# A change to a kernel

A Trainium2 kernel in raw Bass. Each change is traced through the code before it is run; then its result is given, and at the end why.

## The inputs

From the reference program:

~~~python
kernel_name = 'mk_audio_tower_d2_tok_audfeat1024_r4_a8d014'
~~~

The reference program's inputs, by name, type and shape:

~~~text
x: float32 [64, 32, 125]
L0_tok_W: float32 [256, 512]
L0_attn_W_qkv: float32 [256, 4096]
L0_attn_W_out: float32 [2048, 256]
L0_ffn_router_w: float32 [256, 8]
L0_ffn_w1: float32 [8, 256, 704]
L0_ffn_v1: float32 [8, 256, 704]
L0_ffn_w2: float32 [8, 704, 256]
L0_ffn_bias: float32 [256]
L1_attn_w_attn: float32 [256, 768]
L1_attn_b_attn: float32 [768]
L1_attn_la_attn: float32 [256, 16]
L1_attn_lb_attn: float32 [16, 768]
L1_attn_w_proj: float32 [256, 256]
L1_attn_b_proj: float32 [256]
L1_attn_la_proj: float32 [256, 16]
L1_attn_lb_proj: float32 [16, 256]
L1_attn_kv_scale: float32 []
L1_attn_kv_zero_point: float32 []
L1_ffn_W1: float32 [1024, 256]
L1_ffn_b1: float32 [1024]
L1_ffn_W2: float32 [256, 1024]
L1_ffn_b2: float32 [256]
~~~

## The kernel

This version passes the check below. Parts that the changes do not touch are left out, as marked.

~~~python
from contextlib import ExitStack
import concourse.bass as bass
from concourse import mybir
F32 = mybir.dt.float32
BF16 = mybir.dt.bfloat16
I32 = mybir.dt.int32
U32 = mybir.dt.uint32
ALU = mybir.AluOpType
ACT = mybir.ActivationFunctionType
AX = mybir.AxisListType
RMAX = bass.bass_isa.ReduceOp.max
P = 128
B, S, D = 64, 15, 256
T = B * S
NC = 2
TC = T // NC
GRP = 4 * S
NG = T // GRP
GC = NG // NC
GP = 64
NT = T // 120
DK = D // P
KT_TOK = 512 // P
NPAIR = 8
HD0 = 64
NE, F = 8, 704
WE_COLS = DK * 2 * F + 6 * D
W2_AT = DK * 2 * F
EPS = 1e-5
MAGIC = 1.5 * 2.0 ** 23
TOPK = 2
NH1, HD1 = 16, 16
NU = NT // 2
LORA, LORA_SCALE = 16, 2.0
H1 = 1024
HM = H1 // P
NSLOT = (TOPK * T) // P + NE - 1
FH = F // 2
TT = 120
LOGITS_LESS, CHOSEN = 2, 12
def build(nc, a, out, stop=9):
    ctx = ExitStack()
    with ctx:
        def sb(name, shape, dt=F32):
            return ctx.enter_context(nc.sbuf_tensor(name, shape, dt))
        def sem(name):
            return ctx.enter_context(nc.semaphore(name))
        ps = ctx.enter_context(nc.psum_tensor("ps", [P, 8, 512], F32))
# ... lines 49 to 52 left out
        ident = sb("ident", [P, P])
        mean_w = sb("mean_w", [P, P])
        eps = sb("eps", [P, 1])
        rstd = sb("rstd", [TT, NC, 4])
# ... lines 57 to 59 left out
        def cut(n0, n):
            return arena[:, n0:n0 + n]
        QT_AT, KT_AT, PT_AT, V_AT, OT_AT, S_AT = 0, 1920, 2880, 3840, 5888, 7808
        MASK_AT, WQKV_AT, WOUT_AT = 9856, 10816, 11840
# ... lines 64 to 78 left out
        hs = nc.dram_tensor("hs", (T, D), F32, kind="Internal").ap()
        ys = nc.dram_tensor("ys", (TOPK * T + NSLOT * P, D), F32, kind="Internal").ap()
# ... lines 81 to 89 left out
        def small(n0, n, rows=TT):
            return arena[0:rows, 6528 + n0:6528 + n0 + n]
# ... lines 92 to 117 left out
        ROUTE_COLS = TT + 2 * NE * NE + NSLOT + TOPK * NT + P
        route_const = cut(7808, ROUTE_COLS)[0:TT]
        dump_row = cut(7808 + ROUTE_COLS, NSLOT)
        before = route_const[:, 0:TT]
# ... lines 122 to 136 left out
        def lay(n0, n):
            return wide[:, n0:n0 + n]
# ... lines 139 to 151 left out
        w_down_q = lay(33280, 1024).bitcast(BF16).rearrange("p (k n) -> p k n", k=HM)
        stat1 = cut(3840, 384).rearrange("p (u s n) -> p u s n", u=NU, s=3)
        b_q = lay(34304, 2)
        q_stat = lay(34496, 64)
# ... lines 156 to 182 left out
        turned_to_slots, rows_in_set, rows_out_set, experts_set = (
            sem("turned_to_slots"), sem("rows_in_set"), sem("rows_out_set"), sem("experts_set"))
# ... lines 185 to 192 left out
        late_zeroed = sem("late_zeroed")
        proj1_done, qk1_copied, k1_step, k1_set = (
            sem("proj1_done"), sem("qk1_copied"), sem("k1_step"), sem("k1_set"))
        v1_done, v1_biased, v1_step, v1_copied = sem("v1_done"), sem("v1_biased"), sem("v1_step"), sem("v1_copied")
        inv_set = sem("inv_set")
        s1_done, s1_masked, s1_max, s1_less = sem("s1_done"), sem("s1_masked"), sem("s1_max"), sem("s1_less")
        s1_less_pool, prob1_last = sem("s1_less_pool"), sem("prob1_last")
        exp1_done, sum1_done, rec1_done, prob1_set = sem("exp1_done"), sem("sum1_done"), sem("rec1_done"), sem("prob1_set")
        t1_done, pt1_copied, pv1_done, ot1_copied = sem("t1_done"), sem("pt1_copied"), sem("pv1_done"), sem("ot1_copied")
# ... lines 202 to 209 left out
        def less1(u):
            return (s1_less_pool, u) if u in (1, 2) else (s1_less, 1 if u == 0 else 2)
        def bank(b, n=TC):
            return ps[:, b, 0:n]
        def ln_pe(pe, l, c, wait_h):
            wait_h(pe, c)
            if l == 0 and c == 0:
                pe.wait_ge(ones_set, 3)
            for k in range(DK):
                mm = pe.matmul(bank(4 + c), mean_w[:, :], h[:, k, c * TC:(c + 1) * TC],
                               start=(k == 0), stop=(k == DK - 1))
            mm.then_inc(ln_mean, 1)
        def ln_pe_var(pe, l, c):
            pe.wait_ge(ln_sq_set, 2 * l + c + 1)
            for t in range(4):
                for k in range(DK):
                    mm = pe.matmul(ps[0:TT, 6 + c, t:t + 1], ln_sq[:, c, k, t * TT:(t + 1) * TT], mean_w[:, 0:1],
                                   start=(k == 0), stop=(k == DK - 1))
            mm.then_inc(ln_var, 1)
        def ln_pe_spread(pe, l, c):
            if l == 0 and c == 0:
                pe.wait_ge(ident_in, 16)
            pe.wait_ge(ln_rs_set, 2 * l + c + 1)
            for t in range(4):
                mm = pe.matmul(ps[:, 6 + c, t * TT:(t + 1) * TT], rstd[:, c, t:t + 1].broadcast_to([TT, P]),
                               ident[0:TT, 0:TT], start=True, stop=True)
            mm.then_inc(ln_spread, 1)
        def ln_dve_center(dve, l, c, wait_h):
            wait_h(dve, c)
            dve.wait_ge(ln_mean, 2 * l + c + 1)
            dve.tensor_tensor(ln_xc[:, c, :, :], h[:, :, c * TC:(c + 1) * TC],
                              bank(4 + c).unsqueeze(1).broadcast_to([P, DK, TC]), ALU.subtract).then_inc(ln_xc_set, 1)
        def ln_dve_invert(dve, l, c):
            dve.wait_ge(ln_sd_set, 2 * l + c + 1)
            dve.reciprocal(rstd[:, c, :], rstd[:, c, :]).then_inc(ln_rs_set, 1)
        def ln_dve_scale(dve, l, c):
            dve.wait_ge(ln_spread, 2 * l + c + 1)
            if l == 0 and c == 0:
                dve.wait_ge(hn_zeroed, 1)
            for k in range(DK):
                norm_out = (hn_dense[:, k, c * TC:(c + 1) * TC].rearrange("p (g t) -> p g t", g=GC) if l % 2
                            else hn[:, k, c * GC:(c + 1) * GC, 0:GRP])
                i = dve.tensor_tensor(norm_out,
                                      ln_xc[:, c, k, :].rearrange("p (g t) -> p g t", g=GC),
                                      bank(6 + c).rearrange("p (g t) -> p g t", g=GC), ALU.mult)
            i.then_inc(hn_set, 1)
        def ln_act_square(act, l, c):
            act.wait_ge(ln_xc_set, 2 * l + c + 1)
            act.activation(ln_sq[:, c, :, :], ln_xc[:, c, :, :], ACT.Square).then_inc(ln_sq_set, 1)
        def ln_act_sqrt(act, l, c):
            act.wait_ge(ln_var, 2 * l + c + 1)
            act.activation(rstd[:, c, :], ps[0:TT, 6 + c, 0:4], ACT.Sqrt, bias=eps[0:TT, 0:1]).then_inc(ln_sd_set, 1)
        def added(n, m):
            return DK * NC + DK * n + m + 1
        def h_after_tok(eng, c):
            eng.wait_ge(h_added, DK * (c + 1))
        def h_after_att0(eng, c):
            eng.wait_ge(h_added, added(2 * (NPAIR - 1) + c, DK - 1))
        def h_after_moe(eng, c):
            eng.wait_ge(h_moe, DK * (c + 1))
        def h_after_att1(eng, c):
            eng.wait_ge(h_att1, DK * (c + 1))
        tables = iter(range(12))
        def load_table(act, function):
            n = next(tables)
            act.activation(probe[:, n:n + 1], eps[0:1, :], function)
# ... lines 276 to 289 left out
            def next_out_weights(i):
                sp.wait_ge(wo_done, 4 * i)
                sp.dma_start(w_out, a["w_out"][i]).then_inc(wout_in, 16)
            def next_weights(i):
                sp.wait_ge(qk_done, 6 * i)
                sp.dma_start(w_qkv, a["w_qkv"][i]).then_inc(wqkv_in, 16)
# ... lines 296 to 332 left out
        def _(pe):
# ... lines 334 to 346 left out
            def project_qk(i, c, first, banks):
                if c == 0:
                    pe.wait_ge(wqkv_in, 16 * i + 16)
                for n in range(3):
                    if not (first and c == 0 and n < 2):
                        if c == 0 or n == 2:
                            pe.wait_ge(qk_copied, 6 * i + 3 * c + n - 1)
                        else:
                            pe.wait_ge(v_copied[n], i + 1)
                    col = (n + 2) % 3 * P
# ... lines 357 to 360 left out
            def scores(i, c, first):
                pe.wait_ge(qk_copied, 6 * i + 3 * c + 3)
                for b in range(2):
                    if not (first and c == 0):
                        pe.wait_ge(s_masked, 4 * i + 2 * c - 1 + b)
                    for g in range(4):
                        mm = pe.matmul(ps[0:2 * GRP, 2 + b, g * 120:(g + 1) * 120],
                                       qT[:, c * GC + 4 * b + g, :, :].rearrange("p h q -> p (h q)"),
                                       kB[:, 4 * b + g, :, :].rearrange("p r k -> p (r k)"), start=True, stop=True)
                    mm.then_inc(s_done, 1)
            def values(i):
                for vb in range(2):
                    pe.wait_ge(qk_copied, 6 * i + 2 + vb)
                    for t in range(4):
                        for k in range(DK):
                            mm = pe.matmul(ps[:, 1 - vb, t * P:(t + 1) * P],
                                           hn[:, k, 8 * vb + 2 * t:8 * vb + 2 * t + 2, :],
                                           w_qkv[:, k, 3 * P:4 * P], start=(k == 0), stop=(k == DK - 1))
                    mm.then_inc(v_done, 1)
            def turn_probs(n, c, first=False):
                pe.wait_ge(prob_set, n + 1)
                for b in range(2):
                    if not first:
                        pe.wait_ge(pt_copied, 2 * n - 1 + b)
                        pe.wait_ge(h_added, added(n - 2, b))
                    for g in range(4):
                        mm = pe.transpose(ps[:, 4 + b, g * 120:(g + 1) * 120],
                                          sc[0:120, c, 4 * b + g, :, :], ident[0:120, 0:120])
                    mm.then_inc(t_done, 1)
            def weigh_values(i, n, c, first=False):
                pe.wait_ge(v_copied[c], i + 1)
                for b in range(2):
                    pe.wait_ge(pt_copied, 2 * n + b + 1)
                    if not first:
                        pe.wait_ge(ot_copied, 2 * n - 1 + b)
                    for g in range(4):
                        mm = pe.matmul(ps[:, 6 + b, g * 120:(g + 1) * 120], vB[:, c * GC + 4 * b + g, :],
                                       pT[:, 4 * b + g, :], start=True, stop=True)
                    mm.then_inc(pv_done, 1)
            def project_out(i, n, c, last=False):
                pe.wait_ge(ot_copied, 2 * n + 2)
                if c == 0:
                    pe.wait_ge(wout_in, 16 * i + 16)
                for m in range(DK):
                    if last:
                        pe.wait_ge(qk_copied, 6 * NPAIR)
                    else:
                        pe.wait_ge(pt_copied, 2 * n + 3 + m)
                    for k in range(2):
                        mm = pe.matmul(bank(m if last else 4 + m), w_out[:, k, m * P:(m + 1) * P],
                                       oT[:, k, c * TC:(c + 1) * TC], start=(k == 0), stop=(k == 1))
                    mm.then_inc(wo_done, 1)
            def pair(i, first=False):
                if first:
                    pe.wait_ge(hn_set, 1)
# ... lines 416 to 418 left out
                scores(i, 0, first)
                if not first:
                    project_out(i - 1, 2 * i - 2, 0)
                    weigh_values(i - 1, 2 * i - 1, 1)
                else:
                    pe.wait_ge(hn_set, 2)
                values(i)
                project_qk(i, 1, first, [1, 0, 1])
                turn_probs(2 * i, 0, first)
                scores(i, 1, first)
                if not first:
                    project_out(i - 1, 2 * i - 1, 1)
                weigh_values(i, 2 * i, 0, first)
            pair(0, first=True)
            with pe.Fori(1, NPAIR) as i:
                pair(i)
            turn_probs(2 * NPAIR - 1, 1)
            project_out(NPAIR - 1, 2 * NPAIR - 2, 0)
            weigh_values(NPAIR - 1, 2 * NPAIR - 1, 1)
            project_out(NPAIR - 1, 2 * NPAIR - 1, 1, last=True)
            for c in range(NC):
                ln_pe(pe, 1, c, h_after_att0)
            for c in range(NC):
                ln_pe_var(pe, 1, c)
                ln_pe_spread(pe, 1, c)
            pe.wait_ge(route_in, 32)
            for c in range(NC):
                pe.wait_ge(hn_set, 2 + c + 1)
                for t in range(4 * c, 4 * c + 4):
                    for k in range(DK):
                        mm = pe.matmul(ps[0:TT, 4, t * NE:(t + 1) * NE], hn_dense[:, k, t * TT:(t + 1) * TT],
                                       router[:, k, :], start=(k == 0), stop=(k == DK - 1))
                mm.then_inc(logits_done, 1)
            for t in range(NT):
                for k in range(DK):
                    mm = pe.transpose(ps[0:TT, t // 2, (t % 2) * D + k * P:(t % 2) * D + (k + 1) * P],
                                      hn_dense[:, k, t * TT:(t + 1) * TT], ident[:, :])
                if t % 2:
                    mm.then_inc(rows_turned, 1)
            pe.wait_ge(route_step, CHOSEN)
            pos = ps[0:TT, 5, 0:(NT + 1) * NE].rearrange("p (t e) -> p t e", e=NE)
            pe.matmul(pos, ones[:, :], chosen[:, NT, :].unsqueeze(1).broadcast_to([TT, NT + 1, NE]),
                      start=True, stop=False, skip_group_check=True)
            for t in range(NT):
                pe.matmul(pos[:, t + 1:NT + 1, :], ones[:, :],
                          chosen[:, t, :].unsqueeze(1).broadcast_to([TT, NT - t, NE]),
                          start=False, stop=False, skip_group_check=True)
            mm = pe.matmul(pos, before, chosen, start=False, stop=True, skip_group_check=True)
            mm.then_inc(count_done, 1)
            for i in range(TOPK * NT):
                if i % NT == 0:
                    pe.wait_ge(hot_set, i // NT + 1)
                mm = pe.matmul(ps[:, 6, 0:2 * NSLOT], row_hot[0:TT, i, :],
                               tile_hot[0:TT, i, :, :].rearrange("p w s -> p (w s)"),
                               start=(i == 0), stop=(i == TOPK * NT - 1))
            mm.then_inc(turned_to_slots, 1)
            def turn_rows(u, b):
                pe.wait_ge(x_loaded[b], 16 * u + 16)
                for k in range(DK):
                    mm = pe.transpose(ps[:, 7, k * P:(k + 1) * P], x_in_sb[:, b, k * P:(k + 1) * P], ident[:, :])
                mm.then_inc(x_turned, 1)
            def up(t, b, e, banks):
                for j in banks:
                    for k in range(DK):
                        mm = pe.matmul(bank(j, FH), x_T[:, b, k, :],
                                       experts[:, e, k * 2 * F + j * FH:k * 2 * F + (j + 1) * FH],
                                       start=(k == 0), stop=(k == DK - 1))
                    mm.then_inc(up_done, 1)
            def expert_at(t):
                return pe.value_load(expert_of[0:1, bass.ds(t, 1)], min_val=0, max_val=NE - 1)
            def turn_hidden(t, b, first=False):
                pe.wait_ge(hid_set, 2 * t + 2)
                if not first:
                    pe.wait_ge(hidT_a, t)
                    pe.wait_ge(hidT_b, t)
                for f in range(6):
                    n = min(P, F - f * P)
                    mm = pe.transpose(ps[0:n, 4 + f // 4, (f % 4) * P:(f % 4 + 1) * P],
                                      hid[:, b, f * P:f * P + n], ident[:, :])
                    if f in (3, 5):
                        mm.then_inc(hid_turned, 1)
            def down(t, b, first=False):
                e = expert_at(t)
                pe.wait_ge(hidT_a, t + 1)
                pe.wait_ge(hidT_b, t + 1)
                if first:
                    pe.wait_ge(rows_out_set, 1)
                else:
                    pe.wait_ge(y_copied, t)
                for f in range(6):
                    n = min(P, F - f * P)
                    mm = pe.matmul(bank(6, D), hid_T[0:n, b, f, :],
                                   experts[0:n, e, W2_AT + f * D:W2_AT + (f + 1) * D], start=(f == 0), stop=(f == 5))
                mm.then_inc(down_done, 1)
            def expert_tile(u, b, at=2):
                t = 2 * u + b
                e = expert_at(t)
                pe.wait_ge(x_copied, t + 1)
                if at > 0:
                    pe.wait_ge(gelu_done, 2 * t)
                up(t, b, e, (0, 1))
                if at > 0:
                    turn_hidden(t - 1, 1 - b, at == 1)
                up(t, b, e, (2, 3))
                if at != 3:
                    turn_rows(u + b, 1 - b)
                if at > 0:
                    down(t - 1, 1 - b, at == 1)
            pe.wait_ge(experts_set, 1)
            turn_rows(0, 0)
            expert_tile(0, 0, at=0)
            expert_tile(0, 1, at=1)
            with pe.Fori(1, NSLOT // 2 - 1) as u:
                expert_tile(u, 0)
                expert_tile(u, 1)
            expert_tile(NSLOT // 2 - 1, 0)
            expert_tile(NSLOT // 2 - 1, 1, at=3)
            turn_hidden(NSLOT - 1, 1)
            down(NSLOT - 1, 1)
            pe.wait_ge(att1_in, 48)
            for k in range(DK):
                for n in range(2):
                    pe.matmul(ps[:, 2 * k + n, 0:384], lora_att_a[:, k * P:(k + 1) * P],
                              lora_att_b[:, n * 384:(n + 1) * 384], start=True, stop=True)
                mm = pe.matmul(bank(4 + k, D), lora_proj_a[:, k * P:(k + 1) * P], lora_proj_b, start=True, stop=True)
            mm.then_inc(lora_done, 1)
            pe.wait_ge(lora_added, 1)
            for t in range(NT):
                pe.wait_ge(y_mixed, t + 1)
                for m in range(DK):
                    mm = pe.transpose(ps[:, 2 * (t // 4) + m, (t % 4) * TT:(t % 4 + 1) * TT],
                                      y_got[0:TT, 0, t, m * P:(m + 1) * P], ident[0:TT, 0:TT])
                mm.then_inc(y_turned, 1)
            for c in range(NC):
                ln_pe(pe, 2, c, h_after_moe)
            for c in range(NC):
                ln_pe_var(pe, 2, c)
                ln_pe_spread(pe, 2, c)
            def project_qk1(c):
                pe.wait_ge(hn_set, 4 + c + 1)
                for n in range(4):
                    if c == 1 and n >= 2:
                        pe.wait_ge(qk1_copied, 4 + n - 1)
                    for k in range(DK):
                        mm = pe.matmul(bank(n if c == 0 else 5 + 2 * (n % 2)), w_att[:, k, n * P:(n + 1) * P],
                                       hn[:, k, c * GC:(c + 1) * GC, 0:GRP], start=(k == 0), stop=(k == DK - 1))
                    mm.then_inc(proj1_done, 1)
            def values1(c):
                pe.wait_ge(hn_set, 4 + c + 1)
                for t in range(4 * c, 4 * c + 4):
                    if c == 1 and t % 2 == 0:
                        pe.wait_ge(v1_biased, t // 2 - 1)
                    for k in range(DK):
                        mm = pe.matmul(ps[:, 4 + 2 * (t // 2 % 2), (t % 2) * D:(t % 2 + 1) * D],
                                       hn[:, k, 2 * t:2 * t + 2, :], w_att[:, k, 2 * D:3 * D],
                                       start=(k == 0), stop=(k == DK - 1))
                    if t % 2:
                        mm.then_inc(v1_done, 1)
            def scores1(u):
                if u == 0:
                    pe.wait_ge(qk1_copied, 4)
                    pe.wait_ge(lay_zeroed, 3)
                pe.wait_ge(k1_set, u // 2 + 1)
                if u > 0:
                    pe.wait_ge(s1_masked, u)
                for n in range(8):
                    al, f, half = n // 4, n // 2 % 2, n % 2
                    g = 4 * u + 2 * al + half
                    for j in range(4):
                        at = (al * 2 + f) * 2 * GRP
                        mm = pe.matmul(ps[64 * half:64 * half + 64, j, at:at + 2 * GRP].rearrange("p (r k) -> p r k", r=2),
                                       q1[32 * j:32 * j + 32, f, g, :],
                                       k1[32 * j:32 * j + 32, :, f, g * GRP:(g + 1) * GRP], start=True, stop=True)
                mm.then_inc(s1_done, 1)
            def attend1(u):
                if u < NU - 1:
                    pe.wait_ge(prob1_set, u + 1)
                else:
                    pe.wait_ge(prob1_last, 1)
                for n in range(4):
                    if u == 0 and n < 2:
                        pe.wait_ge(v1_biased, 4)
                        pe.wait_ge(qk1_copied, 8)
                    else:
                        pe.wait_ge(pt1_copied, 4 * u + n - 1)
                    for i in range(4):
                        mm = pe.transpose(ps[:, 4 + n % 2, i * P:(i + 1) * P], sc1[u // 2][:, u % 2, i, n, :, :], ident[:, :])
                    mm.then_inc(t1_done, 1)
                pe.wait_ge(v1_copied, min(2, u // 2 + 1))
                pe.wait_ge(pt1_copied, 4 * u + 4)
                if u > 1:
                    pe.wait_ge(ot1_copied, u - 1)
                for f in range(DK):
                    for g in range(4):
                        for j in range(4):
                            mm = pe.matmul(ps[32 * j:32 * j + 32, 6 + u % 2, (4 * f + g) * GRP:(4 * f + g + 1) * GRP],
                                           v1B[:, 4 * u + g, 4 * f + j, :],
                                           pT1[:, u % 2, g // 2, 4 * f + j, (g % 2) * GP:(g % 2) * GP + GRP],
                                           start=True, stop=True)
                mm.then_inc(pv1_done, 1)
            def keep_warm(pe, n):
                if n:
                    pe.wait_ge(qk1_copied, 8)
                for _ in range(n):
                    pe.matmul(bank(7, P), mean_w[:, :], mean_w[:, :], start=True, stop=True)
            project_qk1(0)
            values1(0)
            scores1(0)
            project_qk1(1)
            scores1(1)
            values1(1)
            scores1(2)
            keep_warm(pe, 6)
            scores1(3)
            attend1(0)
            attend1(1)
            keep_warm(pe, 0)
            attend1(2)
            keep_warm(pe, 0)
            attend1(3)
            for c in range(NC):
                pe.wait_ge(ot1_copied, 2 * c + 2)
                if c == 0:
                    pe.wait_ge(s1_masked, NU)
                for m in range(DK):
                    for k in range(DK):
                        mm = pe.matmul(bank(2 * c + m), w_proj[:, k, m * P:(m + 1) * P], oT1[:, k, c * TC:(c + 1) * TC],
                                       start=(k == 0), stop=(k == DK - 1))
                    mm.then_inc(out1_done, 1)
            for c in range(NC):
                ln_pe(pe, 3, c, h_after_att1)
            for c in range(NC):
                ln_pe_var(pe, 3, c)
                ln_pe_spread(pe, 3, c)
            pe.wait_ge(w_q_set, 2)
            for n in range(NC * HM):
                c, m = n // HM, n % HM
                if m == 0:
                    pe.wait_ge(x_q_set, c + 1)
                if n >= 8:
                    pe.wait_ge(hid1_set, n - 7)
                for k in range(DK):
                    mm = pe.matmul(bank(n % 8), w_up_q[:, k, m * P:(m + 1) * P], x_q[:, k, c * TC:(c + 1) * TC],
                                   start=(k == 0), stop=(k == DK - 1))
                mm.then_inc(up1_done, 1)
            pe.wait_ge(hid1_set, HM * NC)
            for k in range(HM):
                pe.wait_ge(hid_q_set, k + 1)
                for c in range(NC):
                    for m in range(DK):
                        mm = pe.matmul(bank(2 * c + m), w_down_q[:, k, m * P:(m + 1) * P],
                                       hid_q[:, k, c * TC:(c + 1) * TC], start=(k == 0), stop=(k == HM - 1))
                        if k == HM - 1:
                            mm.then_inc(down1_done, 1)
        @block.scalar
        def _(act):
            act.wait_ge(ones_set, 3)
            load_table(act, ACT.Sqrt)
            for c in range(NC):
                ln_act_square(act, 0, c)
            for c in range(NC):
                ln_act_sqrt(act, 0, c)
            load_table(act, ACT.Exp)
            def copy_qk(i, c, first, banks):
                for n in range(3):
                    act.wait_ge(qk_done, 6 * i + 3 * c + n + 1)
                    if n == 0:
                        if first and c == 0:
                            act.wait_ge(keys_zeroed, 1)
                        else:
                            act.wait_ge(s_done, 4 * i + 2 * c)
                        for r in range(2):
                            ins = act.activation(kB[HD0 * r:HD0 * (r + 1), :, r, :],
                                                 ps[HD0 * r:HD0 * (r + 1), banks[n], 0:TC]
                                                 .rearrange("p (g k) -> p g k", g=GC), ACT.Copy)
                        ins.then_inc(qk_copied, 1)
                    else:
                        act.activation(qT[:, c * GC:(c + 1) * GC, n - 1, :],
                                       bank(banks[n]).rearrange("p (g q) -> p g q", g=GC), ACT.Copy,
                                       scale=HD0 ** -0.5).then_inc(qk_copied, 1)
            def copy_probs(n, first=False):
                for b in range(2):
                    act.wait_ge(t_done, 2 * n + b + 1)
                    if not first and b == 0:
                        act.wait_ge(pv_done, 2 * n)
                    act.activation(pT[:, 4 * b:4 * b + 4, :], bank(4 + b), ACT.Copy).then_inc(pt_copied, 1)
            def exps(i, c):
                act.wait_ge(s_less, 2 * i + c + 1)
                act.activation(sc[0:120, c, :, :, 0:GRP], sc[0:120, c, :, :, 0:GRP], ACT.Exp).then_inc(exp_done, 1)
            def copy_values(i, first):
                act.wait_ge(v_done, 2 * i + 1)
                if first:
                    act.wait_ge(blocks_zeroed, 1)
                else:
                    act.wait_ge(pv_done, 4 * i - 2)
                for half in range(2):
                    for r in range(2):
                        ins = act.activation(
                            vB[64 * r:64 * r + 64, half:8:2, 64 * r:64 * r + 64],
                            ps[64 * half:64 * half + 64, 1, 0:512].rearrange("p (t r d) -> p t r d", t=4, r=2)[:, :, r, :],
                            ACT.Copy)
                ins.then_inc(v_copied[0], 1)
            def copy_out(n, c):
                for b in range(2):
                    act.wait_ge(pv_done, 2 * n + b + 1)
                    t0 = c * TC + b * 4 * GRP
                    act.activation(oT[:, :, t0:t0 + 4 * GRP].rearrange("p h (g q) -> p g h q", g=4),
                                   bank(6 + b).rearrange("p (g h q) -> p g h q", g=4, h=2),
                                   ACT.Copy).then_inc(ot_copied, 1)
            def pair(i, first=False):
                copy_qk(i, 0, first, [0, 1, 0])
                if not first:
                    copy_probs(2 * i - 1)
                exps(i, 0)
                if not first:
                    copy_out(2 * i - 1, 1)
                copy_values(i, first)
                copy_qk(i, 1, first, [1, 0, 1])
                copy_probs(2 * i, first)
                exps(i, 1)
                copy_out(2 * i, 0)
            pair(0, first=True)
            with act.Fori(1, NPAIR) as i:
                pair(i)
            copy_probs(2 * NPAIR - 1)
            load_table(act, ACT.Sqrt)
            copy_out(2 * NPAIR - 1, 1)
            for c in range(NC):
                ln_act_square(act, 1, c)
            for c in range(NC):
                ln_act_sqrt(act, 1, c)
            load_table(act, ACT.Exp)
            act.wait_ge(route_step, LOGITS_LESS)
            act.activation(prob, prob, ACT.Exp).then_inc(route_exp, 1)
            load_table(act, ACT.Gelu)
            for n in range(NT // 2):
                act.wait_ge(rows_turned, n + 1)
                act.activation(hn_rows[0:TT, 2 * n:2 * n + 2, :], ps[0:TT, n, :], ACT.Copy).then_inc(rows_copied, 1)
            def copy_x(t, b):
                act.wait_ge(x_turned, t + 1)
                act.activation(x_T[:, b, :, :], bank(7, D), ACT.Copy).then_inc(x_copied, 1)
            def expert_tile(t, b, at=2):
                for j in range(2):
                    act.wait_ge(up_done, 4 * t + j + 1)
                    act.activation(hid[:, b, j * FH:(j + 1) * FH], bank(j, FH), ACT.Gelu).then_inc(gelu_done, 1)
                if at > 0:
                    copy_hidden(t - 1, 1 - b)
                if at != 3:
                    copy_x(t + 1, 1 - b)
            def copy_hidden(t, b):
                act.wait_ge(hid_turned, 2 * t + 1)
                act.activation(hid_T[:, b, 0:4, :], ps[:, 4, :], ACT.Copy).then_inc(hidT_a, 1)
            copy_x(0, 0)
            expert_tile(0, 0, at=0)
            expert_tile(1, 1, at=1)
            with act.Fori(1, NSLOT // 2 - 1) as u:
                expert_tile(2 * u, 0)
                expert_tile(2 * u + 1, 1)
            expert_tile(NSLOT - 2, 0)
            expert_tile(NSLOT - 1, 1, at=3)
            copy_hidden(NSLOT - 1, 1)
            load_table(act, ACT.Sqrt)
            for c in range(NC):
                ln_act_square(act, 2, c)
            for c in range(NC):
                ln_act_sqrt(act, 2, c)
            def copy_qk1(c):
                for n in range(4):
                    act.wait_ge(proj1_done, 4 * c + n + 1)
                    src = bank(n if c == 0 else 5 + 2 * (n % 2)).rearrange("p (g t) -> p g t", g=GC)
                    if n < 2:
                        act.activation(q1[:, n, c * GC:(c + 1) * GC, 0:GRP], src, ACT.Identity,
                                       bias=b_q[:, n:n + 1], scale=HD1 ** -0.5).then_inc(qk1_copied, 1)
                    else:
                        act.activation(kq[:, c, n - 2, :].rearrange("p (g t) -> p g t", g=GC), src, ACT.Identity,
                                       bias=b_qk[:, n:n + 1]).then_inc(qk1_copied, 1)
            def part_keys1(c):
                act.wait_ge(k1_step, 4 * c + 4)
                for r in range(2):
                    i = act.activation(k1[:, r, :, c * TC:(c + 1) * TC], kq[:, c, :, :], ACT.Copy,
                                       scale=parity[:, r:r + 1])
                i.then_inc(k1_set, 1)
            def copy_values1(c):
                act.wait_ge(v1_step, 4 * c + 4)
                act.wait_ge(lay_zeroed, 3)
                for half in range(2):
                    for r in range(2):
                        i = act.activation(
                            v1B[64 * r:64 * r + 64, GC * c + half:GC * (c + 1):2, :, HD1 * r:HD1 * (r + 1)],
                            v1[64 * half:64 * half + 64, 4 * c:4 * c + 4, :]
                            .rearrange("p t (n r d) -> p t n r d", r=2, d=HD1)[:, :, :, r, :], ACT.Copy)
                i.then_inc(v1_copied, 1)
            def exps1(u):
                act.wait_ge(*less1(u))
                part = sc1_rows[u // 2][:, u % 2, :, 0:GRP]
                act.activation(part, part, ACT.Exp).then_inc(exp1_done, 1)
            def copy_probs1(u):
                for n in range(4):
                    act.wait_ge(t1_done, 4 * u + n + 1)
                    act.activation(pT1[:, u % 2, n // 2, 4 * (n % 2):4 * (n % 2) + 4, :], ps[:, 4 + n % 2, :],
                                   ACT.Copy).then_inc(pt1_copied, 1)
            def copy_out1(u):
                act.wait_ge(pv1_done, u + 1)
                act.activation(oT1[:, :, u * 4 * GRP:(u + 1) * 4 * GRP], bank(6 + u % 2), ACT.Copy).then_inc(ot1_copied, 1)
            def copies1(u):
                copy_probs1(u)
                copy_out1(u)
            act.wait_ge(inv_set, 2)
            copy_qk1(0)
            part_keys1(0)
            copy_values1(0)
            load_table(act, ACT.Exp)
            copy_qk1(1)
            exps1(0)
            part_keys1(1)
            exps1(1)
            exps1(2)
            copies1(0)
            copy_probs1(1)
# ... lines 838 to 864 left out
        def _(dve):
            dve.memset(mean_w[:, :], 1.0 / D).then_inc(ones_set, 1)
            dve.memset(eps[:, :], EPS).then_inc(ones_set, 1)
            dve.memset(hn[:, :, :, GRP:GP], 0.0).then_inc(hn_zeroed, 1)
# ... lines 869 to 881 left out
            def rows(c):
                return sc[0:120, c, :, :, 0:GRP].rearrange("p g r k -> p (g r) k")
            def stat(c, n):
                return stat0[0:120, c, n, :].unsqueeze(2).broadcast_to([120, 2 * GC, GRP])
            def mask_and_max(i, c, first):
                n = 2 * i + c
                if first:
                    dve.wait_ge(mask0_in, 16)
                    dve.wait_ge(blocks_zeroed, 2)
                else:
                    dve.wait_ge(t_done, 2 * n - 2)
                for b in range(2):
# ... lines 894 to 902 left out
            def sums(i, c):
                n = 2 * i + c
                dve.wait_ge(exp_done, n + 1)
                dve.tensor_reduce(stat0[0:120, c, 1, :], rows(c), AX.X, ALU.add).then_inc(sum_done, 1)
                dve.wait_ge(sum_done, n + 1)
                dve.reciprocal(stat0[0:120, c, 2, :], stat0[0:120, c, 1, :]).then_inc(rec_done, 1)
            def copy_values(i, first):
                dve.wait_ge(v_done, 2 * i + 2)
                if first:
                    dve.wait_ge(blocks_zeroed, 1)
                else:
                    dve.wait_ge(pv_done, 4 * i)
                for half in range(2):
                    for r in range(2):
                        ins = dve.tensor_copy(
                            vB[64 * r:64 * r + 64, 8 + half:16:2, 64 * r:64 * r + 64],
                            ps[64 * half:64 * half + 64, 0, 0:512].rearrange("p (t r d) -> p t r d", t=4, r=2)[:, :, r, :])
                ins.then_inc(v_copied[1], 1)
            def add_out(i, c, last=False):
                n = 2 * i + c
                for m in range(DK):
                    dve.wait_ge(wo_done, 2 * n + m + 1)
                    part = h[:, m, c * TC:(c + 1) * TC]
                    dve.tensor_tensor(part, bank(m if last else 4 + m), part, ALU.add).then_inc(h_added, 1)
            def pair(i, first=False):
                mask_and_max(i, 0, first)
                if not first:
                    add_out(i - 1, 0)
                sums(i, 0)
                copy_values(i, first)
                mask_and_max(i, 1, first)
                if not first:
                    add_out(i - 1, 1)
                sums(i, 1)
            pair(0, first=True)
            with dve.Fori(1, NPAIR) as i:
                pair(i)
            add_out(NPAIR - 1, 0)
            add_out(NPAIR - 1, 1, last=True)
            for c in range(NC):
                ln_dve_center(dve, 1, c, h_after_att0)
# ... lines 944 to 947 left out
            def step(ins):
                nonlocal steps
                steps += 1
                ins.then_inc(route_step, 1)
                dve.wait_ge(route_step, steps)
            def over(x, axis, shape):
                return x.unsqueeze(axis).broadcast_to(shape)
# ... lines 955 to 1014 left out
            def add_moe(c):
                dve.wait_ge(y_turned, 4 * c + 4)
                for m in range(DK):
                    part = h[:, m, c * TC:(c + 1) * TC]
                    dve.scalar_tensor_tensor(part, bank(2 * c + m), moe_bias[:, m:m + 1], part,
                                             ALU.add, ALU.add).then_inc(h_moe, 1)
            def gate_values(t, b):
                for j in range(2):
                    dve.wait_ge(gelu_done, 2 * t + j + 1)
                    dve.wait_ge(up_done, 4 * t + j + 3)
                    part = hid[:, b, j * FH:(j + 1) * FH]
                    dve.tensor_tensor(part, bank(2 + j, FH), part, ALU.mult).then_inc(hid_set, 1)
            def copy_turned(t, b):
                dve.wait_ge(hid_turned, 2 * t + 2)
                dve.tensor_copy(hid_T[:, b, 4, :], ps[:, 5, 0:P])
                dve.tensor_copy(hid_T[0:F - 5 * P, b, 5, :], ps[0:F - 5 * P, 5, P:2 * P]).then_inc(hidT_b, 1)
            def copy_y(u, b, first=False):
                dve.wait_ge(down_done, 2 * u + b + 1)
                if not first:
                    dve.wait_ge(y_stored[b], 16 * u)
                dve.tensor_scalar(y_sb[:, b, :], bank(6, D), slot_gate[:, bass.ds(2 * u + b, 1)], None, ALU.mult)\
                    .then_inc(y_copied, 1)
            def expert_tile(u, b, first=False):
                copy_turned(2 * u + b - 1, 1 - b)
                gate_values(2 * u + b, b)
                copy_y(u + b - 1, 1 - b, first)
            gate_values(0, 0)
            expert_tile(0, 1, first=True)
            expert_tile(1, 0, first=True)
            expert_tile(1, 1)
            with dve.Fori(2, NSLOT // 2) as u:
# ... lines 1046 to 1074 left out
            for w, wide_w in enumerate((w_up, w_down)):
                dve.tensor_reduce(q_stat[:, w:w + 1], wide_w, AX.X, ALU.max, apply_absolute_value=True).then_inc(w_max, 1)
            def to_levels(x, steps, n):
                for s1, s2, op0, op1 in ((inv_scale, kv_zero, ALU.mult, ALU.add), (0.0, 255.0, ALU.max, ALU.min),
                                         (MAGIC, MAGIC, ALU.add, ALU.subtract),
                                         (kv_zero, kv_scale, ALU.subtract, ALU.mult)):
                    dve.tensor_scalar(x, x, s1, s2, op0, op1).then_inc(steps, 1)
                    n += 1
                    dve.wait_ge(steps, n)
            def bias_values1(c):
                for n in range(2):
                    dve.wait_ge(v1_done, 2 * c + n + 1)
                    dve.tensor_tensor(v1[:, 4 * c + 2 * n:4 * c + 2 * n + 2, :],
                                      ps[:, 4 + 2 * n, :].rearrange("p (t n) -> p t n", t=2),
                                      b_v.unsqueeze(1).broadcast_to([P, 2, D]), ALU.add).then_inc(v1_biased, 1)
            def keys1(c):
                dve.wait_ge(qk1_copied, 4 * c + 4)
                to_levels(kq[:, c, :, :], k1_step, 4 * c)
            def values1(c):
                dve.wait_ge(v1_biased, 2 * c + 2)
                to_levels(v1[:, 4 * c:4 * c + 4, :], v1_step, 4 * c)
            def rows1(u):
                return sc1_rows[u // 2][:, u % 2, :, 0:GRP]
            def stats1(u, n):
                return stat1[:, u, n, :].unsqueeze(2).broadcast_to([P, 2 * NH1, GRP])
            def mask_and_max1(u):
# ... lines 1101 to 1105 left out
                for j in range(4):
                    i = dve.tensor_tensor(
                        sc1_rows[u // 2][:, u % 2, 8 * j:8 * j + 8, 0:GRP],
                        bank(j).rearrange("p (n k) -> p n k", n=8),
                        mask1.unsqueeze(1).broadcast_to([P, 8, GRP]), ALU.add)
                i.then_inc(s1_masked, 1)
                dve.wait_ge(s1_masked, u + 1)
                dve.tensor_reduce(stat1[:, u, 0, :], rows1(u), AX.X, ALU.max).then_inc(s1_max, 1)
                if u not in (1, 2):
                    dve.wait_ge(s1_max, u + 1)
                    dve.tensor_tensor(rows1(u), rows1(u), stats1(u, 0), ALU.subtract).then_inc(s1_less, 1)
            def sums1(u):
                dve.wait_ge(exp1_done, u + 1)
                dve.tensor_reduce(stat1[:, u, 1, :], rows1(u), AX.X, ALU.add).then_inc(sum1_done, 1)
                dve.wait_ge(sum1_done, u + 1)
                dve.reciprocal(stat1[:, u, 2, :], stat1[:, u, 1, :]).then_inc(rec1_done, 1)
# ... lines 1122 to 1136 left out
            sums1(3)
            dve.wait_ge(rec1_done, NU)
            dve.tensor_tensor(rows1(NU - 1), rows1(NU - 1), stats1(NU - 1, 2), ALU.mult).then_inc(prob1_last, 1)
            dve.wait_ge(w_all, 1)
            dve.tensor_scalar(q_stat[:, 4:6], q_stat[:, 2:4], 1.0 / 127.0, 1e-8, ALU.mult, ALU.max).then_inc(w_step, 1)
# ... lines 1142 to 1157 left out
            for c in range(NC):
# ... lines 1159 to 1162 left out
                dve.tensor_reduce(q_stat[:, 12 + c:13 + c], part, AX.XY, ALU.max).then_inc(x_range, 1)
                dve.tensor_reduce(q_stat[:, 14 + c:15 + c], part, AX.XY, ALU.min, negate=True).then_inc(x_range, 1)
            def levels(at, all_reduced, step_sem, n):
                dve.wait_ge(all_reduced, 1)
                def col(i):
                    return q_stat[:, at + i:at + i + 1]
                def then(ins):
                    nonlocal n
                    n += 1
                    ins.then_inc(step_sem, 1)
                    dve.wait_ge(step_sem, n)
# ... lines 1174 to 1193 left out
            for n in range(HM):
# ... lines 1195 to 1197 left out
                dve.tensor_reduce(q_stat[:, 32 + n:33 + n], part, AX.XY, ALU.max)
                i = dve.tensor_reduce(q_stat[:, 40 + n:41 + n], part, AX.XY, ALU.min, negate=True)
            i.then_inc(hid_range, 1)
            dve.wait_ge(hid_range, 1)
# ... lines 1202 to 1231 left out
            def normalise(i, c):
                n = 2 * i + c
                pool.wait_ge(rec_done, n + 1)
                part = sc[0:120, c, :, :, 0:GRP].rearrange("p g r k -> p (g r) k")
                pool.tensor_tensor(part, part, stat0[0:120, c, 2, :].unsqueeze(2).broadcast_to([120, 2 * GC, GRP]),
                                   ALU.mult).then_inc(prob_set, 1)
# ... lines 1238 to 1240 left out
            def load_rows(t):
                pool.indirect_dma_start(
                    out=x_in_sb[:, t % 2, :], out_offset=None, in_=hs,
                    in_offset=bass.IndirectOffsetOnAxis(ap=row_in[:, t:t + 1], axis=0)).then_inc(x_loaded[t % 2], 16)
            def store_rows(t):
                pool.wait_ge(y_copied, t + 1)
                pool.indirect_dma_start(
                    out=ys, out_offset=bass.IndirectOffsetOnAxis(ap=row_out[:, t:t + 1], axis=0),
                    in_=y_sb[:, t % 2, :], in_offset=None).then_inc(y_stored[t % 2], 16)
# ... lines 1250 to 1268 left out
            def normalise1(u):
                pool.wait_ge(rec1_done, u + 1)
                part = sc1_rows[u // 2][:, u % 2, :, 0:GRP]
                pool.tensor_tensor(part, part, stat1[:, u, 2, :].unsqueeze(2).broadcast_to([P, 2 * NH1, GRP]),
                                   ALU.mult).then_inc(prob1_set, 1)
            def subtract_max1(u):
                pool.wait_ge(s1_max, u + 1)
                part = sc1_rows[u // 2][:, u % 2, :, 0:GRP]
                pool.tensor_tensor(part, part, stat1[:, u, 0, :].unsqueeze(2).broadcast_to([P, 2 * NH1, GRP]),
                                   ALU.subtract).then_inc(s1_less_pool, 1)
# ... lines 1279 to 1292 left out
def position_table():
    import numpy as np
    pos = np.arange(S, dtype=np.float32)[:, None]
    div = np.exp(np.arange(0, D, 2, dtype=np.float32) * np.float32(-(np.log(10000.0) / D)))
    pe = np.zeros((S, D), dtype=np.float32)
    pe[:, 0::2] = np.sin(pos * div)
    pe[:, 1::2] = np.cos(pos * div)
    return pe
def layer0_mask():
    import numpy as np
    slopes = (np.float64(2.0) ** (-2.0 ** -2.0)) ** np.arange(1, 33, dtype=np.float32)
    slopes = slopes.astype(np.float32)
    b, t = np.divmod(np.arange(GRP), S)
    seen = (b[:, None] == b[None, :]) & (t[:, None] >= t[None, :])
    rel = (t[None, :] - t[:, None]).astype(np.float32)
    m = np.empty((2, GRP, 16, GRP), np.float32)
    for hq in range(2):
        for kv in range(16):
            m[hq, :, kv, :] = np.where(seen, slopes[2 * kv + hq] * rel, np.float32(-1e30))
    return m.reshape(120, 8, 2, GRP)
def layer1_masks():
    import numpy as np
    b, t = np.divmod(np.arange(GRP), S)
    seen = (b[:, None] == b[None, :]) & (t[:, None] >= t[None, :])
    m = np.zeros((2, GP, GRP), np.float32)
    m[:, 0:GRP, :] = np.where(seen, np.float32(0), np.float32(-1e30))
    odd = (np.arange(P) // HD1) % 2
    return np.concatenate([np.stack([1 - odd, odd], axis=1).astype(np.float32), m.reshape(P, GRP)], axis=1)
def kernel(**inputs):
# ... lines 1322 to 1352 left out
    arrays["route_const"] = np.concatenate([
        (r120[:, None] < r120[None, :]).astype(np.float32), np.tile(row, (TT, 1)),
        (1 + TT * np.arange(TOPK * NT)[None, :] + r120[:, None]).astype(np.float32),
        np.tile(np.arange(P, dtype=np.float32), (TT, 1))], axis=1)
# ... lines 1357 to 1369 left out
    arrays["experts"] = np.concatenate([np.concatenate([w1, v1], axis=3).reshape(NE, P, DK * 2 * F),
                                        w2.reshape(NE, P, 6 * D)], axis=2)
    nc = bacc.Bacc("TRN2", target_bir_lowering=False, num_devices=1)
    sent, aps = {}, {}
    for name, x in arrays.items():
        x = np.ascontiguousarray(x)
        sent[name + "_dram"] = x
        aps[name] = nc.dram_tensor(name + "_dram", x.shape, mybir.dt.from_np(x.dtype), kind="ExternalInput").ap()
    out = nc.dram_tensor("out_dram", (P, DK, T), F32, kind="ExternalOutput").ap()
# ... lines 1379 to 1383 left out
~~~

## The check

Each version is built for the chip and then run in the instruction-level simulator with its race detector on. The run must end, and the outputs must be finite and agree with the reference within bounds. A version can fail by a data race, a semaphore race, a deadlock, NaN or inf, wrong values, a read of memory that it has not written, or a refusal by the build. The simulator fills memory that was never written with NaN and refuses most reads of bytes that still belong to an earlier tile.

## Change 1, to the kernel above

~~~diff
--- before.py
+++ after.py
@@ -632,9 +632,9 @@
             scores1(3)
             attend1(0)
             attend1(1)
-            keep_warm(pe, 0)
+            keep_warm(pe, 16)
             attend1(2)
-            keep_warm(pe, 0)
+            keep_warm(pe, 4)
             attend1(3)
             for c in range(NC):
                 pe.wait_ge(ot1_copied, 2 * c + 2)
~~~

### Trace

1. The diff, hunk by hunk.
- `keep_warm(pe, 0)` after `attend1(1)` becomes `keep_warm(pe, 16)`. This adds one wait on `qk1_copied` and 16 matmuls into `bank(7, P)`, that is `ps[:, 7, 0:128]`, reading `mean_w`.
- `keep_warm(pe, 0)` after `attend1(2)` becomes `keep_warm(pe, 4)`. This adds the same wait and 4 matmuls into the same 128 columns.
- No semaphore increment is added, and no shape or allocation changes.

2. Is the added wait satisfiable? `keep_warm` does `pe.wait_ge(qk1_copied, 8)`. `copy_qk1(0)` and `copy_qk1(1)` give four increments each, 8 in total. `attend1(0)` already waits `qk1_copied, 8` before its n = 0 transpose, and `keep_warm(pe, 6)` does so earlier still. Both new waits pass at once on the PE queue, so they add no deadlock. They also hold nothing back.

3. Are the operands legal? `pe.matmul(bank(7, P), mean_w[:, :], mean_w[:, :], start=True, stop=True)` has K = 128, M = 128, N = 128, with fp32 output of 512 bytes inside one 2 KiB bank. `mean_w` is filled by the `dve.memset` counted in `ones_set`, which PE awaited in the first `ln_pe`. This form already runs six times earlier. The operands are sound.

4. Who holds bank 7 around the first new call? The value matmuls of `attend1(u)` write `ps[32 * j:32 * j + 32, 6 + u % 2, ...]`.
- u = 0 writes bank 6, and `pv1_done` reaches 1.
- u = 1 writes bank 7, columns 0 to 479, over all 128 partitions (four j slices of 32), and `pv1_done` reaches 2.
- u = 2 writes bank 6 after `ot1_copied` >= 1.
- u = 3 writes bank 7 after `ot1_copied` >= 2.

5. Who reads bank 7 after u = 1? `copy_out1(1)` on ACT waits `pv1_done, 2`, then reads `bank(6 + u % 2)`, which is bank 7, columns 0 to 479, into `oT1[:, :, 240:480]`. It then raises `ot1_copied` to 2. The place of that call in the ACT program is in omitted lines. Its own wait still forbids it to start before the last matmul of `attend1(1)` completes.

6. Does anything place the 16 matmuls after that copy? On PE the order is the last matmul of `attend1(1)` with `then_inc(pv1_done, 1)`, then `wait_ge(qk1_copied, 8)`, already met, then the writes to `ps[:, 7, 0:128]`. No `ot1_copied` wait lies between. The highest one PE has executed by then is none at all, since `if u > 1` skips it for u = 0 and 1. The ACT read needs `pv1_done` = 2, and the new writes need nothing from ACT later than `pt1_copied` 8. The read and the writes are therefore unordered, on the same bank, all four quadrants and columns 0 to 127.

7. What would the bytes become? Columns 0 to 127 hold f = 0, groups 0, 1 and the first 8 columns of group 2. `start=True` overwrites them with 128 * (1/256)^2 = 1/512. If the writes land first, `oT1` takes a constant there. If they overlap the copy, the Trainium skill's PSUM page describes a TensorE write against a ScalarE read of one bank and quadrant as a collision, which the hardware does not arbitrate. Either way the access is unordered.

8. Does the earlier `keep_warm(pe, 6)` meet the same problem? Bank 7 then holds the results of `project_qk1(1)` for n = 1 and 3, whose last reader is counted in `qk1_copied` 8. That wait covers it, and the first value matmuls into bank 7 come later, in PE order. The helper's wait fits that place only.

9. The second new call, after `attend1(2)`: PE has passed `ot1_copied, 1` and `pt1_copied, 12`. `ot1_copied` = 2 is first awaited inside `attend1(3)`, after these four matmuls. Whether `copy_out1(1)` comes before `copy_probs1(2)` on ACT is in omitted lines, so this place stays open. After it, `attend1(3)` rewrites columns 0 to 479 with `start=True`, so bank 7 for u = 3 is clean.

10. Weighing. Deadlock and refusal are closed by steps 2 and 3. The first fault is the write to `ps[:, 7, 0:128]` straight after `attend1(1)` against ACT's `copy_out1(1)` read. It is unordered on every schedule, because that read depends on the PE's own `pv1_done` increment and PE waits for nothing after it. Wrong values would be a consequence of the same fault, and the race detector should meet the race first. The forecast is a data race on PSUM bank 7.

Verdict before the run: it fails with a data race (chance of passing: 3 in 100).

### Result

The version failed with a data race.

~~~text
PsumBankConflict: PSUM bank conflict (core 0): Activation READ(ps) and the earlier PE WRITE(ps) both use PSUM bank 7, partitions 0-31, and nothing orders them: the earlier instruction is PE instruction #1607 and engine Activation is only synchronized with PE instructions through #1598.
Prior Instruction I-1847 :  PE Matmult out=[dt.float32@ps_set+3584:[[4096, 128], [1, 128]]] in=[dt.float32@mean_w_set:[[128, 128], [1, 128]], dt.float32@mean_w_set:[[128, 128], [1, 128]]] start_tensor_calc=True stop_tensor_calc=True tile_size=(128, 128) tile_position=(0, 0) 
Current Instruction I-2420 : ACT Activation wait:S[pv1_done]>=2 out=[dt.float32@experts_set+26480:[[34816, 128], [960, 2], [1, 240]]] in=[dt.float32@ps_set+3584:[[4096, 128], [1, 480]], 0, 1, 0] func=ActivationFunctionType.Copy  update:S[ot1_copied]++1
~~~

## Trying a fix

Step 6 found it: ACT's `copy_out1(1)`, waiting `pv1_done` >= 2, reads bank 7's 480 columns while a warming matmul, PE #1607, writes 128 of them; ACT is synchronized only through #1598. Step 9's second call needs the same cure: a bank PE already knows is free.

~~~diff
--- before.py
+++ after.py
@@ -617,9 +617,9 @@
                                            start=True, stop=True)
                 mm.then_inc(pv1_done, 1)
-            def keep_warm(pe, n):
+            def keep_warm(pe, n, b=7):
                 if n:
                     pe.wait_ge(qk1_copied, 8)
                 for _ in range(n):
-                    pe.matmul(bank(7, P), mean_w[:, :], mean_w[:, :], start=True, stop=True)
+                    pe.matmul(bank(b, P), mean_w[:, :], mean_w[:, :], start=True, stop=True)
             project_qk1(0)
             values1(0)
@@ -633,7 +633,7 @@
             attend1(0)
             attend1(1)
-            keep_warm(pe, 16)
+            keep_warm(pe, 16, 4)
             attend1(2)
-            keep_warm(pe, 4)
+            keep_warm(pe, 4, 4)
             attend1(3)
             for c in range(NC):
~~~

Before the two calls PE has awaited `pt1_copied` 8 and 12, so ACT's last reads of bank 4 are complete. The next transposes overwrite it in PE order, and ACT reads it only after their `t1_done`. The first call keeps bank 7. No wait or count is added, so no deadlock is expected; the small risk is another use of bank 4 in left-out lines. Chance of passing: 95 in 100.

The patched version passed the check.

The pass bears out the fix for the late calls together; no run tested either alone, and the patched version was not run on a chip. The patch cures the fault without an added wait: all 16 and 4 matmuls remain, and no overlap is given up. "Step 9's second call needs the same cure" guesses at ACT's left-out order, which leaves that place open; in bank 4, `pt1_copied` 12 covers it whatever that order is.

## Why change 1 failed

The deciding rule is that accesses of two engines to one PSUM bank and quadrant must be ordered; it comes from the message and the Trainium skill's PSUM page. That page measures TensorE write against ScalarE read as a collision, with error status and wrong data, so a chip would be harmed whenever the two overlap. If the writes finish first, ACT copies overwritten values (not run).

Before the change, PE's next write to the bank was in `attend1(3)`, behind `pe.wait_ge(ot1_copied, u - 1)`, that is 2.

The trace in hindsight. The forecast was right, by the true cause. Step 6 decided it.

Step 10 says "PE waits for nothing after it"; PE does wait, on `qk1_copied` 8, already met, as step 6 states. Three of its numbers recount correctly: 1/512, columns 0 to 127, `oT1[:, :, 240:480]`.

Step 9, the four matmuls after `attend1(2)`, rested on ACT's left-out order and stays open for bank 7, since the run stopped at the first place. The patched version does not have that exposure, because both late calls use bank 4.

To carry over. When dummy matmuls are added between real ones, find at each call site the other engines' accesses to the same PSUM bank and quadrants that belong before it, reads of earlier results included, and require that they are ordered before the matmuls; a wait that suited an earlier site may already be met at a later one.
